# Instruction order of the retention chunk loop on the tensor, scalar and vector engines, and the cross-chunk state product in `across`

A Trainium2 kernel in raw Bass, reviewed for correctness before it was run.

## The reference

~~~python
import numpy as np
import jax
import jax.numpy as jnp
def _softmax(x, axis=-1):
    return jax.nn.softmax(x, axis=axis)
def _gelu(x):
    return jax.nn.gelu(x, approximate=True)
def _silu(x):
    return jax.nn.silu(x)
def _sigmoid(x):
    return jax.nn.sigmoid(x)
def _layernorm(x, axis=-1, eps=1e-05):
    m = jnp.mean(x, axis=axis, keepdims=True)
    v = jnp.var(x, axis=axis, keepdims=True)
    return (x - m) / jnp.sqrt(v + eps)
def _scatter_add(tgt, idx, src, axis=0):
    return tgt.at[idx].add(src)
def _segment_sum(src, seg, n):
    return jax.ops.segment_sum(src, seg, n)
kernel_name = 'mk_prb_d1_jaxref_r4_e9536c'
def setup_inputs(seed: int=0):
    np.random.seed(seed)
    _w = jnp.asarray
    def _L0_attn_setup():
        import jax, jax.numpy as jnp
        import numpy as np
        D_MODEL = 256
        N_HEADS = 16
        D_HEAD = D_MODEL // N_HEADS
        B, T = (2, 512)
        EPS = 1e-05
        key = jax.random.key(seed)
        ks = jax.random.split(key, 5)
        s = 1.0 / np.sqrt(D_MODEL)
        return {'x': jax.random.normal(ks[0], (B, T, D_MODEL), dtype=jnp.float32), 'W_q': jax.random.normal(ks[1], (D_MODEL, D_MODEL), dtype=jnp.float32) * s, 'W_k': jax.random.normal(ks[2], (D_MODEL, D_MODEL), dtype=jnp.float32) * s, 'W_v': jax.random.normal(ks[3], (D_MODEL, D_MODEL), dtype=jnp.float32) * s, 'W_o': jax.random.normal(ks[4], (D_MODEL, D_MODEL), dtype=jnp.float32) * s, 'gn_weight': jnp.ones((D_MODEL,), dtype=jnp.float32), 'gn_bias': jnp.zeros((D_MODEL,), dtype=jnp.float32)}
    _L0_attn_in = _L0_attn_setup()
    def _L0_ffn_setup():
        import jax, jax.numpy as jnp
        import numpy as np
        D, H, O, E, TOPK = (256, 1024, 256, 8, 2)
        B, L = (2, 512)
        ROUTE_SCALE = 1.0
        key = jax.random.key(seed)
        ks = jax.random.split(key, 7)
        gb = float(np.sqrt(6.0 / (E + D)))
        return {'x': jax.random.normal(ks[0], (B, L, D), dtype=jnp.float32), 'gate_w': jax.random.uniform(ks[1], (E, D), jnp.float32, -gb, gb), 'gate_b': jnp.zeros((E,), jnp.float32), 'w1': jax.random.normal(ks[2], (E, D, H), jnp.float32) * 0.02, 'b1': jnp.zeros((E, H), jnp.float32), 'w2': jax.random.normal(ks[3], (E, H, O), jnp.float32) * 0.02, 'b2': jnp.zeros((E, O), jnp.float32)}
    _L0_ffn_in = _L0_ffn_setup()
    _d = {'L0_attn_x': _L0_attn_in['x'], 'L0_attn_W_q': _L0_attn_in['W_q'], 'L0_attn_W_k': _L0_attn_in['W_k'], 'L0_attn_W_v': _L0_attn_in['W_v'], 'L0_attn_W_o': _L0_attn_in['W_o'], 'L0_attn_gn_weight': _L0_attn_in['gn_weight'], 'L0_attn_gn_bias': _L0_attn_in['gn_bias'], 'L0_ffn_gate_w': _L0_ffn_in['gate_w'], 'L0_ffn_gate_b': _L0_ffn_in['gate_b'], 'L0_ffn_w1': _L0_ffn_in['w1'], 'L0_ffn_b1': _L0_ffn_in['b1'], 'L0_ffn_w2': _L0_ffn_in['w2'], 'L0_ffn_b2': _L0_ffn_in['b2']}
    _x0 = _d['L0_attn_x']
    _d['L0_attn_x'] = jax.random.normal(jax.random.fold_in(jax.random.key(seed), 1), (4, 1024, 256), dtype=_x0.dtype)
    del _x0
    return _d
def reference(L0_attn_x, L0_attn_W_q, L0_attn_W_k, L0_attn_W_v, L0_attn_W_o, L0_attn_gn_weight, L0_attn_gn_bias, L0_ffn_gate_w, L0_ffn_gate_b, L0_ffn_w1, L0_ffn_b1, L0_ffn_w2, L0_ffn_b2):
    def _L0_attn_ref(x, W_q, W_k, W_v, W_o, gn_weight, gn_bias):
        import jax, jax.numpy as jnp
        import numpy as np
        D_MODEL = 256
        N_HEADS = 16
        D_HEAD = D_MODEL // N_HEADS
        B, T = (2, 512)
        EPS = 1e-05
        b, t, dm = x.shape
        h, dh = (N_HEADS, D_HEAD)
        gammas = 1.0 - 2.0 ** (-5.0 - jnp.arange(h, dtype=jnp.float32))
        q = (x @ W_q.T).reshape(b, t, h, dh)
        k = (x @ W_k.T).reshape(b, t, h, dh)
        v = (x @ W_v.T).reshape(b, t, h, dh)
        idx = jnp.arange(t)
        diff = idx[:, None] - idx[None, :]
        pow_ = jnp.maximum(diff, 0).astype(jnp.float32)
        decay = jnp.where(diff >= 0, gammas[:, None, None] ** pow_, 0.0)
        scale = jnp.sqrt(jnp.float32(dh))
        attn = jnp.einsum('bihd,bjhd->bhij', q, k) * decay[None] / scale
        y = jnp.einsum('bhij,bjhd->bihd', attn, v)
        mean = y.mean(axis=(1, 3), keepdims=True)
        var = y.var(axis=(1, 3), keepdims=True)
        yn = (y - mean) / jnp.sqrt(var + EPS)
        yn = yn.reshape(b, t, dm) * gn_weight + gn_bias
        return yn @ W_o.T
    def _L0_ffn_ref(x, gate_w, gate_b, w1, b1, w2, b2):
        import jax, jax.numpy as jnp
        import numpy as np
        D, H, O, E, TOPK = (256, 1024, 256, 8, 2)
        B, L = (2, 512)
        ROUTE_SCALE = 1.0
        Bb, Ll, Dd = x.shape
        N = Bb * Ll
        x_flat = x.reshape(N, Dd)
        logits = x_flat @ gate_w.T + gate_b
        probs = jax.nn.softmax(logits * ROUTE_SCALE, axis=-1)
        topk_vals, topk_idx = jax.lax.top_k(probs, TOPK)
        dense_gate = jnp.zeros((N, E), probs.dtype).at[jnp.arange(N)[:, None], topk_idx].set(topk_vals)
        h = jax.nn.relu(jnp.einsum('nd,edh->neh', x_flat, w1) + b1)
        y = jnp.einsum('neh,eho->neo', h, w2) + b2
        out_flat = jnp.einsum('ne,neo->no', dense_gate, y)
        return out_flat.reshape(Bb, Ll, O)
    x = L0_attn_x
    xn = _layernorm(x, axis=-1)
    x = x + _L0_attn_ref(xn, L0_attn_W_q, L0_attn_W_k, L0_attn_W_v, L0_attn_W_o, L0_attn_gn_weight, L0_attn_gn_bias) + _L0_ffn_ref(xn, L0_ffn_gate_w, L0_ffn_gate_b, L0_ffn_w1, L0_ffn_b1, L0_ffn_w2, L0_ffn_b2)
    return x
_drawn_inputs = setup_inputs
def setup_inputs(seed=0):
    import zlib
    import numpy as np
    out = dict(_drawn_inputs(seed))
    spreads = {'L0_attn_gn_weight': (1.0, 0.2),
     'L0_attn_gn_bias': (0.0, 0.1),
     'L0_ffn_gate_b': (0.0, 0.721),
     'L0_ffn_b1': (0.0, 0.474),
     'L0_ffn_b2': (0.0, 0.1)}
    factors = {}
    for name, (base, spread) in spreads.items():
        noise = np.random.default_rng([zlib.crc32(name.encode()), seed]).standard_normal(out[name].shape)
        drawn = base * np.exp(spread * noise) if base else spread * noise
        out[name] = jnp.asarray(drawn.astype(out[name].dtype))
    for name, factor in factors.items():
        out[name] = (out[name] * factor).astype(out[name].dtype)
    return out
~~~

## The kernel before

This version passed the check below.

Parts that the change does not touch are left out, as marked.

~~~python
from contextlib import ExitStack
import numpy as np
import concourse.bass as bass
from concourse import mybir
F32 = mybir.dt.float32
FR = mybir.dt.float32r
BF16 = mybir.dt.bfloat16
I32 = mybir.dt.int32
ALU = mybir.AluOpType
ACT = mybir.ActivationFunctionType
AX = mybir.AxisListType.X
P = 128
B, T, D = 4, 1024, 256
KC = D // P
NT = B * T // P
CB = T // P
H, DH = 16, 16
HP = P // DH
HB = 4
NB = H // HB
QH = 2
QR = QH * DH
E, F = 8, 1024
FC = F // P
SLOT = 256
SJ = SLOT // P
NS = (2 * NT * P - E) // SLOT + E
NK = NT * P // SLOT
EPS = 1e-5
GRP = 4
NG = NT // GRP
BIG = 1e30
W = D + 2
PASSES = ((0, 0), (0, 1), (1, 0))
def constants():
# ... lines 36 to 40 left out
    same = local[:, None] == local[None, :]
    decay = np.stack([same * (gam[c * HP + local] ** P)[:, None] for c in range(KC)], 1)
    keep = np.ones((P, NT + 1))
    keep[:, ::CB] = 0.0
    cols = {
# ... lines 46 to 52 left out
        "slot_rows": np.tile(np.arange(NK) * float(SLOT), (P, 1)),
        "slot_no": np.tile(np.arange(NS) * 1.0, (P, 1)),
        "pair_no": (np.arange(NT)[None, :, None] * P + i[:, None, None]).repeat(2, 2).reshape(P, -1) * 2.0
        + np.tile([0.0, 1.0], NT),
        "spare_no": 2.0 * NT * P + i[:, None] * SJ + np.arange(SJ)[None, :],
        "rank_low": np.tile(E - np.arange(E) * 1.0, (P, 1)),
# ... lines 59 to 79 left out
def build(nc, where, x, wq_t, wkv_t, wo_t, gn, gate_t, gate_b, w1, w2, b1, b2, const, out):
    xs_rows = nc.dram_tensor("xs_rows", [NS * SLOT, W], F32).ap()
    pair_rows = nc.dram_tensor("pair_rows", [2 * NT * P + SLOT, D], F32).ap()
# ... lines 83 to 86 left out
    with ExitStack() as ctx:
        def sb(name, shape, dt=F32):
            return ctx.enter_context(nc.sbuf_tensor(name, shape, dt))
        def sem(name):
            return ctx.enter_context(nc.semaphore(name))
# ... lines 92 to 105 left out
        C = {k: cst[:, a:b] for k, (a, b) in where.items()}
# ... lines 107 to 155 left out
        fr.at = diag_at + 2 * KC * F
        kq_t = fr(2, 2, 2, KC * P)
        k_r = fr(2, 2, D)
        fr.at = diag_at + 4 * KC * F
        s_r = fr(2, 2, NB, HB * P)
        state_r = fr(2, KC * P)
        def v_part(par, part, g0=0, groups=NB):
            return bass.AP(v_wide.tensor, v_wide[:, par, g0, part * DH:part * DH + 1].offset,
# ... lines 164 to 199 left out
        ps = ctx.enter_context(nc.psum_tensor("ps", [P, 8, 512], F32))
# ... lines 201 to 217 left out
        def _(sp):
# ... lines 219 to 237 left out
            def queries_to_diagonal(n, par):
                wait(sp, s["s_psum"], NB * (n - 1))
                sp.wait_ge(s["kqt_h"], n + 1)
                sp.wait_ge(s["kqt_l"], n + 1)
                for h in range(HP):
                    r = slice(h * DH, (h + 1) * DH)
                    sp.dma_start(q_diag[r, par, :, :, h % QH * P:(h % QH + 1) * P].bitcast(F32).rearrange("p s c i -> p (s c) i"),
                                 kq_t[r, par, 1].bitcast(F32).rearrange("p s (c i) -> p (s c) i", c=KC)).then_inc(s[f"q_diag{par}"], 16)
            sp.wait_ge(s["ln_xn"], 1)
            tokens_stage(0, 0)
# ... lines 248 to 326 left out
        def _(pool):
            nc.gpsimd.memset(spare_rows[:], 0.0).then_inc(s["zeroed"], 1)
            nc.gpsimd.memset(state_r.bitcast(F32), 0.0).then_inc(s["r_zero"], 1)
            for par in range(2):
                nc.gpsimd.memset(q_diag[:, par].bitcast(F32), 0.0).then_inc(s["r_zero"], 1)
# ... lines 332 to 348 left out
            def step(i, par):
# ... lines 350 to 359 left out
                if within(i - 1, NT):
                    pool.wait_ge(s["st_h"], i)
                    nc.gpsimd.tensor_tensor(state_r[:, 1], state_f.rearrange("p c i -> p (c i)"),
                                            state_r[:, 0].bitcast(F32), ALU.subtract).then_inc(s["st_l"], 1)
                if within(i + 2, NT):
                    chunk_scatter(i + 2, par)
# ... lines 366 to 376 left out
                        ys[:, j * D:(j + 1) * D], None).then_inc(s["pairs_out"], 16)
            def slot_step(sl, par):
                if within(sl + 1, NS):
                    w1_low(sl + 1, 1 - par)
                if within(sl - 1, NS):
                    rows_scatter(sl - 1, 1 - par)
            w1_low(0, 0)
            step(NT, NT % 2)
            run_steps(pool, 0, NS + 1, 2, NS - 1, slot_step)
            for q in range(NT // 2):
                pool.wait_ge(s[f"pair_in{q % 4}"], q // 4 * 16 + 16)
                nc.gpsimd.tensor_tensor(y_pair[:, q % 4, :, 0], y_pair[:, q % 4, :, 0], y_pair[:, q % 4, :, 1], ALU.add).then_inc(s["y_sum"], 1)
        @block.scalar
        def _(act):
            def ln_std(g, par):
                act.wait_ge(s["ln_var"], g + 1)
                nc.scalar.activation(std[:, par], mean_var[:, par, :, 1], ACT.Sqrt, bias=eps_col[:, 0:1]).then_inc(s["ln_std"], 1)
            def ln_copies(g, par):
                wait(act, s["ln_logit_psum"], g - 1)
                for k in range(KC):
                    act.wait_ge(s["ln_t_psum"], KC * g + k + 1)
                    nc.scalar.activation(x_grp_t[:, par, k], ps[:, 2 * par + k, :], ACT.Copy).then_inc(s["ln_t_sb"], 1)
                act.wait_ge(s["ln_xg"], g + 1)
                nc.scalar.activation(xn[:, bass.ds(g * GRP, GRP), :], x_grp[:, par], ACT.Copy).then_inc(s["ln_xn"], 1)
            def ln_logit_copy(g, par):
                act.wait_ge(s["ln_logit_psum"], g + 1)
                wait(act, s["ln_back_psum"], g - 1)
                nc.scalar.activation(logit_t[:, par], ps[0:E, 4 + par, :], ACT.Copy).then_inc(s["ln_logit_t"], 1)
            def step(g, par):
                if within(g + 1, NG):
                    ln_std(g + 1, 1 - par)
                if within(g, NG):
                    ln_copies(g, par)
                if within(g - 1, NG):
                    ln_logit_copy(g - 1, 1 - par)
            def proj_weight_high(n):
                dst, name = ((wq, "wq_in"), (wkv, "wkv_in"), (wo, "wo_in"))[n]
                act.wait_ge(s[name], 16)
                nc.scalar.activation(dst[:].rearrange("p s k n -> p s (k n)")[:, 0], w_raw[n], ACT.Copy).then_inc(s["w_split_h"], 1)
            for g in range(-1, NG + 1):
                step(g, g % 2)
                if g >= NG - 3 and g < NG:
                    proj_weight_high(g - (NG - 3))
            def w_high(k, sl, par):
                raw, parts_ = ((w1_raw, w1_r), (w2_raw, w2_r))[k]
                act.wait_ge(s[f"w{k + 1}_in{par}"], (sl - par) * 8 + 16)
                wait(act, s["ys_psum"] if k else s["h_psum"], sl - 1 if k else FC // 2 * (sl - 1))
                nc.scalar.activation(parts_[par][:, 0], raw[par], ACT.Copy).then_inc(s[f"w{k + 1}_h"], 1)
            def score_high(i, par, g):
                act.wait_ge(s["s_f"], NB * i + g + 1)
                wait(act, s["y_psum"], i - 1)
                nc.scalar.activation(s_r[:, par, 0, g], s_f[:, g], ACT.Copy).then_inc(s["s_h"], 1)
            def chunk(i, par):
                n, np_ = i + 1, 1 - par
                if within(n, NT):
                    act.wait_ge(s["kqt_psum"], n + 1)
                    wait(act, s["across_done"], n - 1)
                    nc.scalar.activation(kq_t[:, np_, :, 0], ps[:, 5, :].rearrange("p (w n) -> p w n", w=2), ACT.Copy).then_inc(s["kqt_h"], 1)
                if within(i, NT):
                    score_high(i, par, 0)
                    score_high(i, par, 1)
                if within(i + 2, NT):
                    m = i + 2
                    act.wait_ge(s["xt_psum"], m + 1)
                    wait(act, s["q_psum"], m - 1)
                    nc.scalar.activation(xt[:, par, 0], ps[:, 4, 0:256], ACT.Copy).then_inc(s["xt_h"], 1)
                if within(i, NT):
                    score_high(i, par, 2)
                    score_high(i, par, 3)
                if isinstance(i, int) and i == -2:
                    act.wait_ge(s["r_zero"], 4)
                    act.wait_ge(s["route"], 1)
                    nc.scalar.activation(rt[2], rt[1], ACT.Exp).then_inc(s["route_exp"], 1)
                if isinstance(i, int) and i == NT - 1:
                    w_high(0, 0, 0)
                if within(n, NT):
                    act.wait_ge(s["k_f"], n + 1)
                    wait(act, s["u_psum"], n - 1)
                    nc.scalar.activation(k_r[:, np_, 0], kq_f[:, np_, 0:D], ACT.Copy).then_inc(s["k_h"], 1)
                if within(i - 1, NT):
                    act.wait_ge(s["st_f"], i + 1)
                    act.wait_ge(s["across_done"], i)
                    nc.scalar.activation(state_r[:, 0], state_f.rearrange("p c i -> p (c i)"), ACT.Copy).then_inc(s["st_h"], 1)
                if within(n, NT):
                    act.wait_ge(s["v_f"], n + 1)
                    wait(act, s["y_psum"], n - 1)
                    nc.scalar.activation(v_part(np_, 0), v_f[:, np_].rearrange("p (g h d) -> p g h d", g=NB, h=HB), ACT.Copy).then_inc(s["v_h"], 1)
                if within(i - 2, NT):
                    m = i - 2
                    act.wait_ge(s["yt_psum"], m + 1)
                    nc.scalar.activation(y_t[:, bass.ds(m, 1)].rearrange("p a c i -> p (a c i)"), ps[:, 6, 0:256], ACT.Copy).then_inc(s["y_t"], 1)
                if within(i + 2, NT):
                    m = i + 2
                    act.wait_ge(s["k_f"], m + 1)
                    wait(act, s["v_l"], m - 1)
                    nc.scalar.activation(v_f[:, par], ps[:, 4, D:2 * D], ACT.Copy).then_inc(s["v_f"], 1)
            run_steps(act, -2, NT, 4, 28, chunk)
            def xs_high(sl, par):
                act.wait_ge(s["xst_psum"], sl + 1)
                wait(act, s["h_psum"], FC // 2 * sl)
                nc.scalar.activation(xs_r[:, 0], ps[:, par, :], ACT.Copy).then_inc(s["xst_h"], 1)
            def hidden(sl, par, hp):
                m = sl * (FC // 2) + hp
                act.wait_ge(s["h_psum"], m + 1)
                wait(act, s["h_l"], m - 3)
                for o in range(2):
                    last = nc.scalar.activation(h_f[hp][:, o * SLOT:(o + 1) * SLOT], ps[:, 2 + hp, o * SLOT:(o + 1) * SLOT], ACT.Relu,
                                                bias=b1_slot[:, par, 2 * hp + o:2 * hp + o + 1])
                last.then_inc(s["h_f"], 1)
            def hidden_high(sl, hp):
                act.wait_ge(s["h_f"], sl * (FC // 2) + hp + 1)
                wait(act, s["ys_psum"], sl)
                nc.scalar.activation(h_r[:, 0, hp * 2 * SLOT:(hp + 1) * 2 * SLOT], h_f[hp], ACT.Copy).then_inc(s["h_h"], 1)
            def slot_step(sl, par):
                if within(sl + 1, NS):
# ... lines 492 to 514 left out
            scale = gn_ab[:, 0].rearrange("p b h c -> p (b h) c")
            shift = gn_ab[:, 1].rearrange("p b h c -> p (b h) c")
            def norm_half(hb, par):
                for c in range(KC):
                    nc.scalar.activation(y_t[:, hb * 4:hb * 4 + 4, c], y_t[:, hb * 4:hb * 4 + 4, c], ACT.Identity,
                                         scale=scale[:, hb:hb + 1, c], bias=shift[:, hb:hb + 1, c]).then_inc(s["yn_f"], 1)
                act.wait_ge(s["yn_f"], hb * 2 + 2)
                wait(act, s["o_psum"], hb - 1)
                nc.scalar.activation(yn_r[:, par, 0].rearrange("p c (t i) -> p t c i", t=4), y_t[:, hb * 4:hb * 4 + 4],
                                     ACT.Copy).then_inc(s["yn_h"], 1)
            for hb in range(2 * B):
                norm_half(hb, hb % 2)
        @block.tensor
        def _(pe):
            pe.wait_ge(s["consts_in"], 16)
            pe.wait_ge(s["small_in"], 32)
            def parts(out_ap, lhs, rhs, start, stop, **kw):
                for n, (a, b) in enumerate(PASSES):
                    last = pe.matmul(out_ap, lhs(a), rhs(b), start=start and n == 0, stop=stop and n == 2, **kw)
                return last
            def ln_transposes(g, par):
                pe.wait_ge(s["ln_xg"], g + 1)
                wait(pe, s["ln_t_sb"], KC * (g - 1))
                for k in range(KC):
                    for t in range(GRP):
                        last = pe.transpose(ps[:, 2 * par + k, t * P:(t + 1) * P], x_grp[:, par, t, k * P:(k + 1) * P], ident)
                    last.then_inc(s["ln_t_psum"], 1)
            def ln_logits(g, par):
                pe.wait_ge(s["ln_t_sb"], KC * (g + 1))
                wait(pe, s["ln_logit_t"], g - 1)
                for k in range(KC):
                    last = pe.matmul(ps[0:E, 4 + par, :], gate_w[:, k, :], x_grp_t[:, par, k, :], start=(k == 0), stop=(k == KC - 1))
                last.then_inc(s["ln_logit_psum"], 1)
            def ln_back(g, par):
                pe.wait_ge(s["ln_logit_t"], g + 1)
                wait(pe, s["ln_logit"], g - 1)
                for t in range(GRP):
                    last = pe.transpose(ps[:, 6 + par, t * E:(t + 1) * E], logit_t[:, par, t * P:(t + 1) * P], ident[0:E, 0:E])
                last.then_inc(s["ln_back_psum"], 1)
            def ln_step(g, par):
                if within(g, NG):
                    ln_transposes(g, par)
                if within(g - 1, NG):
                    ln_logits(g - 1, 1 - par)
                if within(g - 2, NG):
                    ln_back(g - 2, par)
            for g in range(NG + 2):
                ln_step(g, g % 2)
            def x_transposes(n, par):
                pe.wait_ge(s[f"xc{par}"], (n - par) * 8 + 16)
                wait(pe, s["v_f"], n)
                for k in range(KC):
                    last = pe.transpose(ps[:, 4, k * P:(k + 1) * P], x_chunk[par][:, k * P:(k + 1) * P], ident)
                last.then_inc(s["xt_psum"], 1)
            def projections(n, par):
                pe.wait_ge(s["xt_h"], n + 1)
                pe.wait_ge(s["xt_l"], n + 1)
                for m, (a, b) in enumerate(PASSES):
                    for k in range(KC):
                        last = pe.matmul(ps[:, 4, :], xt[:, par, a, k * P:(k + 1) * P], wkv[:, b, k, :],
                                         start=(m == 0 and k == 0), stop=(m == 2 and k == KC - 1))
                last.then_inc(s["kv_psum"], 1)
                wait(pe, s["kqt_h"], n)
                wait(pe, s["kqt_l"], n)
                for m, (a, b) in enumerate(PASSES):
                    for k in range(KC):
                        last = pe.matmul(ps[:, 5, 0:D], xt[:, par, a, k * P:(k + 1) * P], wq[:, b, k, :],
                                         start=(m == 0 and k == 0), stop=(m == 2 and k == KC - 1))
                last.then_inc(s["q_psum"], 1)
            def kq_transposes(n, par):
                pe.wait_ge(s["k_f"], n + 1)
                pe.wait_ge(s["q_f"], n + 1)
                for c in range(2 * KC):
                    last = pe.transpose(ps[:, 5, c * P:(c + 1) * P], kq_f[:, par, c * P:(c + 1) * P], ident)
                last.then_inc(s["kqt_psum"], 1)
            def scores(n, par):
                pe.wait_ge(s["kqt_h"], n + 1)
                pe.wait_ge(s["kqt_l"], n + 1)
                pe.wait_ge(s[f"q_diag{par}"], (n - par) * 64 + 128)
                for c in range(KC):
                    for m, (a, b) in enumerate(PASSES):
                        for g in range(NB):
                            rows = slice(g * QR, (g + 1) * QR)
                            if c == 0 and m == 0:
                                wait(pe, s["s_f"], NB * (n - 1) + g + 1 if not isinstance(n, int) or n > 0 else 0)
                            last = pe.matmul(ps[:, g, c * QH * P:(c + 1) * QH * P], kq_t[rows, par, 0, a, c * P:(c + 1) * P],
                                             q_diag[rows, par, b, c], start=(m == 0), stop=(m == 2))
                            if c == KC - 1 and m == 2:
                                last.then_inc(s["s_psum"], 1)
            def across(n, par):
                wait(pe, s["st_h"], n)
                wait(pe, s["st_l"], n)
                wait(pe, s["y_f"], n)
                y_bank = ps[:, 7, :].rearrange("p (h s d) -> p h s d", h=H, s=2)
                for c in range(KC):
                    last = parts(y_bank[:, c * HP:(c + 1) * HP, 0], lambda a: kq_t[:, par, 1, a, c * P:(c + 1) * P],
                                 lambda b: state_r[:, b, c * P:(c + 1) * P], c == 0, False, skip_group_check=True)
                last.then_inc(s["across_done"], 1)
            def inside(n, par):
                pe.wait_ge(s["s_h"], NB * (n + 1))
                pe.wait_ge(s["s_l_pool"], 2 * (n + 1))
                pe.wait_ge(s["s_l_dve"], 2 * (n + 1))
                for h in range(H):
                    g, col = h % HP // QH, (h // HP * QH + h % QH) * P
                    for a in range(2):
                        last = pe.matmul(ps[:, 7, h // HB * P:(h // HB + 1) * P],
                                         s_r[:, par, a, g, col:col + P],
                                         v_wide[:, par, h // HB, h % HB * P:(h % HB + 1) * P], start=False,
                                         stop=(h == H - 1 and a == 1), skip_group_check=True)
                last.then_inc(s["y_psum"], 1)
            def state_sums(n, par):
                pe.wait_ge(s["k_h"], n + 1)
                pe.wait_ge(s["k_l"], n + 1)
                pe.wait_ge(s["v_h"], n + 1)
                pe.wait_ge(s["v_l"], n + 1)
                wait(pe, s["y_t"], n - 1)
                for c in range(KC):
                    last = parts(ps[:, 6, 256 + c * P:256 + (c + 1) * P], lambda a: k_r[:, par, a, c * P:(c + 1) * P],
                                 lambda b: v_part(par, b, c * HP // HB, HP // HB), c == 0, c == KC - 1, skip_group_check=True)
                last.then_inc(s["u_psum"], 1)
            def y_transposes(n, par):
                pe.wait_ge(s["y_f"], n + 1)
                wait(pe, s["y_t"], n)
                pe.wait_ge(s["st_t"], min(n + 2, NT) if isinstance(n, int) else n + 2)
                for c in range(KC):
                    last = pe.transpose(ps[:, 6, c * P:(c + 1) * P], y_f[:, par, c * P:(c + 1) * P], ident)
                last.then_inc(s["yt_psum"], 1)
            def chunk(i, par):
                if within(i + 1, NT):
                    kq_transposes(i + 1, 1 - par)
                if within(i, NT):
                    scores(i, par)
                if within(i + 2, NT):
                    x_transposes(i + 2, par)
                if within(i - 1, NT):
                    state_sums(i - 1, 1 - par)
                    inside(i - 1, 1 - par)
                if within(i - 2, NT):
                    y_transposes(i - 2, par)
                if within(i + 2, NT):
                    projections(i + 2, par)
                if within(i, NT):
                    across(i, par)
            pe.wait_ge(s["ln_logit"], NG)
            x_transposes(0, 0)
            pe.wait_ge(s["w_split_h"], 3)
            pe.wait_ge(s["w_split_l"], 3)
            projections(0, 0)
            pe.wait_ge(s["route_mask"], 1)
            pe.wait_ge(s["tables_done"], 3)
            for k in range(2):
                last = pe.matmul(ps[:, 6 + k, 0:NT * E], token_sets[:, k], mask_bf[:], start=True, stop=True)
            last.then_inc(s["route_psum"], 1)
            chunk(-1, 1)
            pe.wait_ge(s["rows_done"], 2)
            pe.wait_ge(s["r_zero"], 4)
            run_steps(pe, 0, NT, 4, 28, chunk)
            def slot_transposes(sl, par):
                pe.wait_ge(s[f"xs_in{par}"], (sl - par) * 8 + 16)
                wait(pe, s["xst_h"], sl - 1)
                wait(pe, s["xst_l"], sl - 1)
                for k in range(KC):
                    for j in range(SJ):
                        last = pe.transpose(ps[:, par, (k * SJ + j) * P:(k * SJ + j + 1) * P], xs[:, par, j, k * P:(k + 1) * P], ident)
                last.then_inc(s["xst_psum"], 1)
            def layer1(sl, par):
                pe.wait_ge(s["w1_h"], sl + 1)
                pe.wait_ge(s["w1_l"], sl + 1)
                pe.wait_ge(s["xst_h"], sl + 1)
                pe.wait_ge(s["xst_l"], sl + 1)
                for hp in range(FC // 2):
                    wait(pe, s["h_f"], (sl - 1) * (FC // 2) + hp + 1 if not isinstance(sl, int) or sl else 0)
                    for o in range(2):
                        for m, (a, b) in enumerate(PASSES):
                            for k in range(KC):
                                at = k * F + (2 * hp + o) * P
                                last = pe.matmul(ps[:, 2 + hp, o * SLOT:(o + 1) * SLOT], w1_r[par][:, a, at:at + P],
                                                 xs_r[:, b, k * SLOT:(k + 1) * SLOT],
                                                 start=(m == 0 and k == 0), stop=(m == 2 and k == KC - 1))
                    last.then_inc(s["h_psum"], 1)
            def layer2(sl, par):
                pe.wait_ge(s["w2_h"], sl + 1)
                pe.wait_ge(s["w2_l"], sl + 1)
                wait(pe, s["ys_sb"], sl - 1)
                for hc in range(FC):
                    if hc % 2 == 0:
                        pe.wait_ge(s["h_l"], sl * (FC // 2) + hc // 2 + 1)
                    for j in range(SJ):
                        at = hc * SLOT + j * P
                        last = parts(ps[:, 6 + par, j * D:(j + 1) * D], lambda a: h_r[:, a, at:at + P],
                                     lambda b: w2_r[par][:, b, hc * D:(hc + 1) * D], hc == 0 and j == 0, hc == FC - 1, skip_group_check=True)
                last.then_inc(s["ys_psum"], 1)
            def slot_step(sl, par):
                layer1(sl, par)
                if within(sl + 1, NS):
                    slot_transposes(sl + 1, 1 - par)
                layer2(sl, par)
            pe.wait_ge(s["s_f"], NT * NB)
            slot_transposes(0, 0)
            chunk(NT, NT % 2)
            chunk(NT + 1, 1 - NT % 2)
            slot_step(0, 0)
# ... lines 717 to 719 left out
            pe.matmul(ps[:, 6, 0:2 * B * KC], C["group_mean"], gn_t[:, 0:2].rearrange("p a b c -> p (a b c)"),
                      start=True, stop=True).then_inc(s["gn_avg_psum"], 1)
            pe.wait_ge(s["gn_chain"], 5)
            run_steps(pe, 2, NS, 2, NS - 1, slot_step)
            pe.wait_ge(s["ys_sb"], NS)
            def out_half(hb, par):
# ... lines 726 to 728 left out
                for t in range(4):
                    for m, (a, b) in enumerate(PASSES):
                        for k in range(KC):
                            last = pe.matmul(ps[:, par * 2 + t // 2, t % 2 * D:(t % 2 + 1) * D], yn_r[:, par, a, k, t * P:(t + 1) * P], wo[:, b, k, :],
                                             start=(m == 0 and k == 0 and t % 2 == 0), stop=(m == 2 and k == KC - 1), skip_group_check=True)
                last.then_inc(s["o_psum"], 1)
            run_steps(pe, 0, 2 * B, 2, 2 * B, out_half)
        @block.vector
        def _(dve):
# ... lines 738 to 782 left out
            V = nc.vector
# ... lines 784 to 823 left out
                chained(V.tensor_copy(before[:, 1:E], last_t[:, 0:E - 1]))
                chained(V.tensor_tensor(tokens, last_t, before, ALU.subtract))
                chained(V.tensor_tensor(rk[:], tokens.unsqueeze(2).to_broadcast([P, E, NK]),
                                        C["slot_rows"].unsqueeze(1).to_broadcast([P, E, NK]), ALU.is_gt))
                chained(V.tensor_reduce(slots, rk[:], AX, ALU.add))
                chained(V.memset(ones_e, 1.0))
                chained(V.tensor_tensor_scan(slot_end, ones_e, slots, 0.0, ALU.mult, ALU.add))
                chained(V.tensor_tensor(base, slot_end, slots, ALU.subtract))
                chained(V.scalar_tensor_tensor(base, base, float(SLOT), before, ALU.mult, ALU.subtract))
            def rows_of_tokens():
                chained(V.tensor_tensor(upto, upto, by_expert, ALU.subtract))
                chained(V.tensor_tensor(upto, upto, base.unsqueeze(2).to_broadcast([P, E, NT]), ALU.add))
                chained(V.tensor_tensor(rest, ps[:, 7, 0:NT * E].rearrange("p (t e) -> p t e", t=NT),
                                        upto.rearrange("p e t -> p t e"), ALU.add))
                for k, onehot in enumerate((first, second)):
                    chained(V.tensor_tensor(tmp, rest, onehot, ALU.mult))
                    chained(V.tensor_reduce(rs[:, 4 + k], tmp, AX, ALU.add))
                    V.tensor_copy(rows2[:, :, k], rs[:, 4 + k]).then_inc(s["rows_done"], 1)
            def experts_of_slots():
                chained(V.tensor_tensor(rse, C["slot_no"].unsqueeze(2).to_broadcast([P, NS, E]),
                                        slot_end.unsqueeze(1).to_broadcast([P, NS, E]), ALU.is_ge))
                chained(V.tensor_reduce(slot_expert[:], rse, AX, ALU.add))
                chained(V.tensor_scalar(slot_expert[:], slot_expert[:], float(E - 1), None, ALU.min))
                V.tensor_copy(expert_of[:], slot_expert[:]).then_inc(s["route_done"], 1)
            def tokens_low(m, par):
                dve.wait_ge(s["xt_h"], m + 1)
                wait(dve, s["q_psum"], m - 1)
                V.tensor_tensor(xt[:, par, 1], ps[:, 4, 0:256], xt[:, par, 0].bitcast(F32), ALU.subtract).then_inc(s["xt_l"], 1)
            def keys_and_queries(m, par):
                dve.wait_ge(s["kv_psum"], m + 1)
                wait(dve, s["k_l"], m - 1)
                wait(dve, s["kqt_psum"], m - 1)
                V.tensor_tensor(kq_f[:, par, 0:D], ps[:, 4, 0:D], C["tab_k"], ALU.mult).then_inc(s["k_f"], 1)
                dve.wait_ge(s["q_psum"], m + 1)
                V.tensor_tensor(kq_f[:, par, D:2 * D], ps[:, 5, 0:D], C["tab_q"], ALU.mult).then_inc(s["q_f"], 1)
            def transposed_low(n, par):
                dve.wait_ge(s["kqt_h"], n + 1)
                wait(dve, s["across_done"], n - 1)
                V.tensor_tensor(kq_t[:, par, :, 1], ps[:, 5, :].rearrange("p (w n) -> p w n", w=2),
                                kq_t[:, par, :, 0].bitcast(F32), ALU.subtract).then_inc(s["kqt_l"], 1)
            def values_low(n, par):
                dve.wait_ge(s["v_h"], n + 1)
                V.tensor_tensor(v_part(par, 1), v_f[:, par].rearrange("p (g h d) -> p g h d", g=NB, h=HB),
                                v_part(par, 0).bitcast(F32), ALU.subtract).then_inc(s["v_l"], 1)
            def score_low(i, par, g):
                dve.wait_ge(s["s_h"], NB * i + g + 1)
                wait(dve, s["y_psum"], i - 1)
                V.tensor_tensor(s_r[:, par, 1, g], s_f[:, g], s_r[:, par, 0, g].bitcast(F32), ALU.subtract).then_inc(s["s_l_dve"], 1)
            def masked_scores(i, g):
                dve.wait_ge(s["s_psum"], NB * i + g + 1)
                if g % 2 == 0:
                    wait(dve, s["s_l_pool"], 2 * (i - 1) + g // 2 + 1 if not isinstance(i, int) or i > 0 else 0)
                V.tensor_tensor(s_f[:, g].rearrange("p (h i) -> p h i", h=HB), ps[:, g, :].rearrange("p (h i) -> p h i", h=HB),
                                C["causal"].unsqueeze(1).to_broadcast([P, HB, P]), ALU.mult).then_inc(s["s_f"], 1)
            def new_state(m):
                dve.wait_ge(s["u_psum"], m + 1)
                dve.wait_ge(s["st_f"], m + 1)
                V.tensor_tensor(state_t, ps[:, 6, 256:512].rearrange("p (c i) -> p c i", c=KC), state_f, ALU.add).then_inc(s["st_t"], 1)
                dve.wait_ge(s["st_t"], m + 1)
                wait(dve, s["st_h"], m)
                wait(dve, s["st_l"], m)
                V.scalar_tensor_tensor(state_f, state_t, C["keep"][:, bass.ds(m + 1, 1)], decay, ALU.mult, ALU.mult).then_inc(s["st_f"], 1)
            def output_stats(m):
                dve.wait_ge(s["y_t"], m + 1)
                for c in range(KC):
                    V.bn_stats(y_stats[:, c, bass.ds(m, 1)].rearrange("p a k -> p (a k)"),
                               y_t[:, bass.ds(m, 1), c].rearrange("p a i -> p (a i)")).then_inc(s["y_stats"], 1)
            def output_sum(m, par):
                dve.wait_ge(s["y_psum"], m + 1)
                wait(dve, s["yt_psum"], m - 1)
                V.tensor_reduce(y_f[:, par].rearrange("p (h d) -> p h d", h=H),
                                ps[:, 7, :].rearrange("p (h s d) -> p h d s", h=H, s=2), AX, ALU.add).then_inc(s["y_f"], 1)
            def chunk(i, par):
                if within(i + 1, NT):
                    transposed_low(i + 1, 1 - par)
                if within(i, NT):
                    for g in range(NB):
                        masked_scores(i, g)
                if within(i + 2, NT):
                    tokens_low(i + 2, par)
                if within(i, NT):
                    score_low(i, par, 1)
                if within(i - 1, NT):
                    new_state(i - 1)
                if within(i, NT):
                    score_low(i, par, 3)
                if within(i - 3, NT):
                    output_stats(i - 3)
                if within(i - 1, NT):
                    output_sum(i - 1, 1 - par)
                if within(i + 1, NT):
                    values_low(i + 1, 1 - par)
                if within(i + 2, NT):
                    keys_and_queries(i + 2, par)
            shifted_logits()
            tokens_low(0, 0)
            first_expert()
            second_expert()
            keys_and_queries(0, 0)
            slots_of_experts()
            transposed_low(0, 0)
            gate_values()
            tokens_low(1, 1)
            rows_of_tokens()
            values_low(0, 0)
            keys_and_queries(1, 1)
            experts_of_slots()
            dve.wait_ge(s["ln_xn"], NG)
            V.memset(state_f, 0.0).then_inc(s["st_f"], 1)
            run_steps(dve, 0, NT, 4, 28, chunk)
            def xs_low(sl, par):
                dve.wait_ge(s["xst_h"], sl + 1)
                wait(dve, s["h_psum"], FC // 2 * sl)
                V.tensor_tensor(xs_r[:, 1], ps[:, par, :], xs_r[:, 0].bitcast(F32), ALU.subtract).then_inc(s["xst_l"], 1)
            def ys_gated(sl, par):
                dve.wait_ge(s["ys_psum"], sl + 1)
                dve.wait_ge(s[f"bias_in{par}"], (sl - par) * 16 + 32)
                wait(dve, s["pairs_out"], 32 * sl)
                V.tensor_tensor(ys.rearrange("p (j d) -> p j d", j=SJ), ps[:, 6 + par, :].rearrange("p (j d) -> p j d", j=SJ),
                                b2_slot[:, par].unsqueeze(1).to_broadcast([P, SJ, D]), ALU.add).then_inc(s["ys_sum"], 1)
                dve.wait_ge(s["ys_sum"], sl + 1)
                dve.wait_ge(s["pair_slot"], sl + 1)
                for j in range(SJ):
                    last = V.tensor_scalar(ys[:, j * D:(j + 1) * D], ys[:, j * D:(j + 1) * D], gate_slot[:, par, j:j + 1], None, ALU.mult)
                last.then_inc(s["ys_sb"], 1)
            def pair_copy(sl, par):
                dve.wait_ge(s[f"xs_in{par}"], (sl - par) * 8 + 16)
                wait(dve, s["pairs_out"], 32 * (sl - 1))
                V.tensor_copy(gate_slot[:, par], xs[:, par, :, D + 1])
                V.tensor_copy(pair_slot[:, par], xs[:, par, :, D]).then_inc(s["pair_slot"], 1)
            def w2_low(sl, par):
                dve.wait_ge(s["w2_h"], sl + 1)
                V.tensor_tensor(w2_r[par][:, 1], w2_raw[par], w2_r[par][:, 0].bitcast(F32), ALU.subtract).then_inc(s["w2_l"], 1)
            def slot_step(sl, par):
                if within(sl - 1, NS):
                    ys_gated(sl - 1, 1 - par)
                for hp in range(FC // 2):
                    m = sl * (FC // 2) + hp
# ... lines 962 to 1025 left out
def kernel(L0_attn_x, L0_attn_W_q, L0_attn_W_k, L0_attn_W_v, L0_attn_W_o, L0_attn_gn_weight, L0_attn_gn_bias,
# ... lines 1027 to 1046 left out
    arrays = {k: np.ascontiguousarray(v) for k, v in arrays.items()}
    nc = bacc.Bacc("TRN2", target_bir_lowering=False, num_devices=1)
    args = {k: nc.dram_tensor(k, v.shape, mybir.dt.from_np(v.dtype), kind="ExternalInput").ap() for k, v in arrays.items()}
    out = nc.dram_tensor("out", (B, T, D), F32, kind="ExternalOutput").ap()
# ... lines 1051 to 1054 left out
~~~

## The change

The chunk loop now puts work on the current chunk's scores ahead of preparation for the next chunk. TensorE issues `scores(i)` before `kq_transposes(i + 1)`, ScalarE makes the first two high score parts before copying the next transposes, and VectorE masks scores before `transposed_low(i + 1)`. In `across`, one 256-column matmul multiplies the high query part by the high and low state halves together, and a 128-column matmul adds low query times high state. This uses the two column halves per head that `output_sum` already adds, so each half of the model width takes two matmuls instead of three.

~~~diff
--- before.py
+++ after.py
@@ -427,15 +427,15 @@
                 wait(act, s["y_psum"], i - 1)
                 nc.scalar.activation(s_r[:, par, 0, g], s_f[:, g], ACT.Copy).then_inc(s["s_h"], 1)
             def chunk(i, par):
                 n, np_ = i + 1, 1 - par
+                if within(i, NT):
+                    score_high(i, par, 0)
+                    score_high(i, par, 1)
                 if within(n, NT):
                     act.wait_ge(s["kqt_psum"], n + 1)
                     wait(act, s["across_done"], n - 1)
                     nc.scalar.activation(kq_t[:, np_, :, 0], ps[:, 5, :].rearrange("p (w n) -> p w n", w=2), ACT.Copy).then_inc(s["kqt_h"], 1)
-                if within(i, NT):
-                    score_high(i, par, 0)
-                    score_high(i, par, 1)
                 if within(i + 2, NT):
                     m = i + 2
                     act.wait_ge(s["xt_psum"], m + 1)
                     wait(act, s["q_psum"], m - 1)
@@ -565,16 +565,17 @@
                 wait(pe, s["v_f"], n)
                 for k in range(KC):
                     last = pe.transpose(ps[:, 4, k * P:(k + 1) * P], x_chunk[par][:, k * P:(k + 1) * P], ident)
                 last.then_inc(s["xt_psum"], 1)
-            def projections(n, par):
+            def key_value_projection(n, par):
                 pe.wait_ge(s["xt_h"], n + 1)
                 pe.wait_ge(s["xt_l"], n + 1)
                 for m, (a, b) in enumerate(PASSES):
                     for k in range(KC):
                         last = pe.matmul(ps[:, 4, :], xt[:, par, a, k * P:(k + 1) * P], wkv[:, b, k, :],
                                          start=(m == 0 and k == 0), stop=(m == 2 and k == KC - 1))
                 last.then_inc(s["kv_psum"], 1)
+            def query_projection(n, par):
                 wait(pe, s["kqt_h"], n)
                 wait(pe, s["kqt_l"], n)
                 for m, (a, b) in enumerate(PASSES):
                     for k in range(KC):
@@ -606,10 +607,13 @@
                 wait(pe, s["st_l"], n)
                 wait(pe, s["y_f"], n)
                 y_bank = ps[:, 7, :].rearrange("p (h s d) -> p h s d", h=H, s=2)
                 for c in range(KC):
-                    last = parts(y_bank[:, c * HP:(c + 1) * HP, 0], lambda a: kq_t[:, par, 1, a, c * P:(c + 1) * P],
-                                 lambda b: state_r[:, b, c * P:(c + 1) * P], c == 0, False, skip_group_check=True)
+                    heads = y_bank[:, c * HP:(c + 1) * HP]
+                    both = state_r[:, :, c * P:(c + 1) * P].rearrange("p s (h d) -> p h s d", h=HP)
+                    pe.matmul(heads, kq_t[:, par, 1, 0, c * P:(c + 1) * P], both, start=(c == 0), stop=False, skip_group_check=True)
+                    last = pe.matmul(heads[:, :, 0], kq_t[:, par, 1, 1, c * P:(c + 1) * P], state_r[:, 0, c * P:(c + 1) * P],
+                                     start=False, stop=False, skip_group_check=True)
                 last.then_inc(s["across_done"], 1)
             def inside(n, par):
                 pe.wait_ge(s["s_h"], NB * (n + 1))
                 pe.wait_ge(s["s_l_pool"], 2 * (n + 1))
@@ -639,28 +643,30 @@
                 for c in range(KC):
                     last = pe.transpose(ps[:, 6, c * P:(c + 1) * P], y_f[:, par, c * P:(c + 1) * P], ident)
                 last.then_inc(s["yt_psum"], 1)
             def chunk(i, par):
+                if within(i, NT):
+                    scores(i, par)
                 if within(i + 1, NT):
                     kq_transposes(i + 1, 1 - par)
-                if within(i, NT):
-                    scores(i, par)
                 if within(i + 2, NT):
                     x_transposes(i + 2, par)
                 if within(i - 1, NT):
                     state_sums(i - 1, 1 - par)
                     inside(i - 1, 1 - par)
                 if within(i - 2, NT):
                     y_transposes(i - 2, par)
                 if within(i + 2, NT):
-                    projections(i + 2, par)
+                    key_value_projection(i + 2, par)
+                    query_projection(i + 2, par)
                 if within(i, NT):
                     across(i, par)
             pe.wait_ge(s["ln_logit"], NG)
             x_transposes(0, 0)
             pe.wait_ge(s["w_split_h"], 3)
             pe.wait_ge(s["w_split_l"], 3)
-            projections(0, 0)
+            key_value_projection(0, 0)
+            query_projection(0, 0)
             pe.wait_ge(s["route_mask"], 1)
             pe.wait_ge(s["tables_done"], 3)
             for k in range(2):
                 last = pe.matmul(ps[:, 6 + k, 0:NT * E], token_sets[:, k], mask_bf[:], start=True, stop=True)
@@ -874,12 +880,13 @@
                 if g % 2 == 0:
                     wait(dve, s["s_l_pool"], 2 * (i - 1) + g // 2 + 1 if not isinstance(i, int) or i > 0 else 0)
                 V.tensor_tensor(s_f[:, g].rearrange("p (h i) -> p h i", h=HB), ps[:, g, :].rearrange("p (h i) -> p h i", h=HB),
                                 C["causal"].unsqueeze(1).to_broadcast([P, HB, P]), ALU.mult).then_inc(s["s_f"], 1)
-            def new_state(m):
+            def state_sum(m):
                 dve.wait_ge(s["u_psum"], m + 1)
                 dve.wait_ge(s["st_f"], m + 1)
                 V.tensor_tensor(state_t, ps[:, 6, 256:512].rearrange("p (c i) -> p c i", c=KC), state_f, ALU.add).then_inc(s["st_t"], 1)
+            def new_state(m):
                 dve.wait_ge(s["st_t"], m + 1)
                 wait(dve, s["st_h"], m)
                 wait(dve, s["st_l"], m)
                 V.scalar_tensor_tensor(state_f, state_t, C["keep"][:, bass.ds(m + 1, 1)], decay, ALU.mult, ALU.mult).then_inc(s["st_f"], 1)
@@ -893,18 +900,19 @@
                 wait(dve, s["yt_psum"], m - 1)
                 V.tensor_reduce(y_f[:, par].rearrange("p (h d) -> p h d", h=H),
                                 ps[:, 7, :].rearrange("p (h s d) -> p h d s", h=H, s=2), AX, ALU.add).then_inc(s["y_f"], 1)
             def chunk(i, par):
-                if within(i + 1, NT):
-                    transposed_low(i + 1, 1 - par)
                 if within(i, NT):
                     for g in range(NB):
                         masked_scores(i, g)
+                if within(i + 1, NT):
+                    transposed_low(i + 1, 1 - par)
                 if within(i + 2, NT):
                     tokens_low(i + 2, par)
                 if within(i, NT):
                     score_low(i, par, 1)
                 if within(i - 1, NT):
+                    state_sum(i - 1)
                     new_state(i - 1)
                 if within(i, NT):
                     score_low(i, par, 3)
                 if within(i - 3, NT):
~~~

## The check

The check is the build for the chip, then a run in the instruction-level simulator with its race detector on. The run must end, and the outputs must be finite and agree with the reference within bounds. The ways it can end:

A. it passes
B. a data race: two accesses to the same memory (SBUF, PSUM or DRAM) that nothing orders, a PSUM bank conflict among them
C. a semaphore race: a wait that different increments can meet, or an increment or clear that is not ordered with a wait and can change what the wait sees
D. deadlock or hang: instructions wait on each other for ever, whether the build finds the cycle, the simulator stops, or the run times out
E. NaN or inf turns up in an output or on the way
F. wrong values: finite, but they differ from the reference by more than the check allows
G. a read of memory that was never written or still holds another tile's data, or an access out of bounds
H. the build refuses the kernel: no space, an operand or instruction that the hardware rules do not allow, or a check of the builder such as low-precision accumulation
I. the chip stops the program with an error

## The review, before the run

**Accumulation in bank 7 (`across`, `inside`, `output_sum`).**
- `heads` is [128, 8, 2, 16], which is 256 contiguous columns. `both` is [128, 8, 2, 16] with steps 16, 256, 1. The element order agrees: s=0 takes high×high and s=1 takes high×low.
- The second matmul adds low×high into s=0. These are the three products of `PASSES`, and `output_sum` reduces over `s`.
- The Trainium skill's PSUM page says a starting matmul clears the written bits of the whole bank for the quadrants it writes, and that a later non-starting matmul overwrites where a bit is clear and adds where it is set.
- For c=0 the start writes columns 0–255. For c=1, `start=False` meets clear bits and overwrites columns 256–511. The low×high matmul and all of `inside` then add. No second start occurs in the group.
- The s=1 columns, formerly first written by `inside`, now hold a finite product. For chunk 0, Pool's memset of all `state_r` is waited for with `pe.wait_ge(s["r_zero"], 4)`.
- Reuse of bank 7 is held by `wait(pe, s["y_f"], n)`. The earlier routing read is held by `rows_done` ≥ 2.

**Operand legality.** Three free dimensions on a float32r moving operand already occur in `state_sums` through `v_part`. The output stays inside one bank.

**Deadlock.**
- `scores(i)` needs `kqt_h`, `kqt_l` ≥ i+1, the `q_diag` DMA for i, and `s_f` of chunk i-1. All come from trip i-1.
- ScalarE's `score_high(i, 0/1)` needs `masked_scores(i)`, which needs only `scores(i)` and Pool's previous trip.
- `kqt_h(i+1)` then needs `kq_transposes(i+1)` and `across(i-1)`. `transposed_low` follows it, then `query_projection(i+2)`.
- `y_transposes(i-2)` waits for `st_t` ≥ i. VectorE reaches `state_sum(i-1)` after the masks, `transposed_low`, `tokens_low` and `score_low(i, 1)`, whose TensorE inputs are all issued earlier in trip i.
- `across(i)` waits for `st_h`, `st_l` and `y_f` at i, produced in trip i without `across(i)`. No cycle appears.

**Bank 5.** `kq_transposes(i+1)` follows `query_projection(i+1)`, which waited for both readers of the old transposes, and it waits for `q_f` itself. The swap with `scores` does not weaken this.

**Banks 0–3.** `scores` keeps its per-bank wait on `s_f`. Before chunk 0, the LN readers are closed by `ln_logits` waiting on `ln_t_sb`.

**Banks 4 and 6.** Their order and waits are unchanged. `state_sum` and `new_state` are split but adjacent, and the `st_t` wait remains.

**`kq_t`, `q_diag`, `s_r`.** Writers of `kq_t` still wait for `across_done` ≥ i, which also follows `scores(i-1)` on TensorE. `q_diag` is reloaded only after `s_psum` shows `scores(n-2)` done. `s_r` is held by `y_psum`.

**`s_f`, the least trusted place.**
- Even groups wait for `s_l_pool`. For odd groups, `score_low(i-1, g)` waited for `s_h`, which closes ScalarE's read. The remaining pair is VectorE's own read in `score_low(i-1, g)` and its later write in `masked_scores(i, g)`.
- The old order also covered this through `k_f` → `kq_transposes` → `kqt_h`.
- For i ≥ 2 it is still covered: `across(i-1)` waits for `st_h` ≥ i-1, hence `new_state(i-2)`, which follows `score_low(i-1, 1)`. Its wait for `y_f` ≥ i-1 follows `score_low(i-1, 3)`.
- For i = 1 those counts are zero, so only program order on one in-order engine remains. It is write-after-read, with other VectorE work between the two, so in-order reads precede the write. A detector demanding a semaphore even here would object.

**Semaphore counts.** Each moved block keeps its increments and wait values, and no semaphore gains a second incrementer. At i = NT-1 there is no next chunk to transpose, so the handover to the expert phase keeps its order.

**Numerics.** The same three products are summed in fp32 in a slightly different order.

Chances: A 0.82, B 0.08, C 0.01, D 0.03, E 0.01, F 0.02, G 0.01, H 0.02, I 0.00.

Forecast: A.

## The result

The version failed with a data race.

~~~text
RaceCondition: Single-core race (core 0)
WRITE(arena_f) without proper synchronization with prior op READ(arena_f) which is DVE instruction #178, but this WRITE is only synchronized with DVE instructions through #177.
Prior Instruction I-4209 : DVE TensorTensor wait:S[s_h]>=2 out=[dt.float32r@arena_r_set+15872:[[22016, 128], [1, 512]]] in=[dt.float32@arena_f_set+2048:[[12352, 128], [1, 512]], dt.float32@arena_r_set+13824:[[22016, 128], [1, 512]]] op=AluOpType.subtract  update:S[s_l_dve]++1
Current Instruction I-4224 : DVE TensorTensor wait:S[s_psum]>=6 out=[dt.float32@arena_f_set+2048:[[12352, 128], [1, 512]]] in=[dt.float32@ps_set+512:[[4096, 128], [1, 512]], dt.float32@cst_set+128:[[1314, 128], [0, 4], [1, 128]]] op=AluOpType.mult  update:S[s_f]++1
~~~

## The repair

A later version passed the same check. Against the failing version:

~~~diff
--- before.py
+++ after.py
@@ -871,20 +871,20 @@
                 dve.wait_ge(s["v_h"], n + 1)
                 V.tensor_tensor(v_part(par, 1), v_f[:, par].rearrange("p (g h d) -> p g h d", g=NB, h=HB),
                                 v_part(par, 0).bitcast(F32), ALU.subtract).then_inc(s["v_l"], 1)
             def score_low(i, par, g):
                 dve.wait_ge(s["s_h"], NB * i + g + 1)
                 wait(dve, s["y_psum"], i - 1)
                 V.tensor_tensor(s_r[:, par, 1, g], s_f[:, g], s_r[:, par, 0, g].bitcast(F32), ALU.subtract).then_inc(s["s_l_dve"], 1)
             def masked_scores(i, g):
                 dve.wait_ge(s["s_psum"], NB * i + g + 1)
-                if g % 2 == 0:
-                    wait(dve, s["s_l_pool"], 2 * (i - 1) + g // 2 + 1 if not isinstance(i, int) or i > 0 else 0)
+                low = s["s_l_pool"] if g % 2 == 0 else s["s_l_dve"]
+                wait(dve, low, 2 * (i - 1) + g // 2 + 1 if not isinstance(i, int) or i > 0 else 0)
                 V.tensor_tensor(s_f[:, g].rearrange("p (h i) -> p h i", h=HB), ps[:, g, :].rearrange("p (h i) -> p h i", h=HB),
                                 C["causal"].unsqueeze(1).to_broadcast([P, HB, P]), ALU.mult).then_inc(s["s_f"], 1)
             def state_sum(m):
                 dve.wait_ge(s["u_psum"], m + 1)
                 dve.wait_ge(s["st_f"], m + 1)
                 V.tensor_tensor(state_t, ps[:, 6, 256:512].rearrange("p (c i) -> p c i", c=KC), state_f, ALU.add).then_inc(s["st_t"], 1)
             def new_state(m):
                 dve.wait_ge(s["st_t"], m + 1)
                 wait(dve, s["st_h"], m)
~~~

## Why

**The pair.** The prior instruction waits for `S[s_h]>=2` and updates `s_l_dve`. In `score_low`, `NB * i + g + 1` is 2 for i = 0, g = 1, so this is `score_low(0, 1)` reading `s_f[:, 1]`.

The current instruction waits for `S[s_psum]>=6` and updates `s_f`. In `masked_scores` the same expression is 6 for i = 1, g = 1, so this is `masked_scores(1, 1)` writing `s_f[:, 1]`. It is a write after a read, both on VectorE. The version waited for `s_l_pool` on even groups only; odd groups had no wait on their own engine's read.

**How the old order hid it.** The end of VectorE's trip 0 is `keys_and_queries(2, ...)`, which comes after both `score_low` calls and raises `k_f` and `q_f` to 3. `kq_transposes(2)` waits for both. Two paths then led to the write in trip 1:
- On TensorE, `scores(1)` stood after `kq_transposes(2)`, so `s_psum` carried the order.
- On VectorE, `transposed_low(2)` stood before the masks and waited for `kqt_h` at 3, which ScalarE raises after `kq_transposes(2)`.

The change moved `scores` ahead of `kq_transposes` and the masks ahead of `transposed_low`, so both paths went at once. By the code, either move alone would have left one path (not run).

**What remained in trip 1.** `scores(1)` follows TensorE's trip 0. There `key_value_projection(2, ...)` waits for `xt_l` at 3, which `tokens_low(2)` raises, and `query_projection(2, ...)` waits for `kqt_l` at 2. In the new VectorE order `tokens_low(2)` stands directly before `score_low(0, 1)`. That fits the message: ordered through #177, the read being #178. The mapping of #177 to `tokens_low(2)` is inferred from code order.

`across(0)` adds nothing, because its wait counts are zero. From i = 2 on, `across(i - 1)` waits for `st_h` and `y_f` at i - 1. Those counts need `new_state(i - 2)` and `output_sum(i - 2)`, which follow `score_low(i - 1, 1)` and `score_low(i - 1, 3)` respectively. By that reading trip 1 is the exposed one.

**The repair.** These lines remove the fault:

`low = s["s_l_pool"] if g % 2 == 0 else s["s_l_dve"]`
`wait(dve, low, 2 * (i - 1) + g // 2 + 1 if not isinstance(i, int) or i > 0 else 0)`

VectorE raises `s_l_dve` twice per chunk, for g = 1 and then g = 3. For i = 1 the waits are 1 for g = 1 and 2 for g = 3, exactly the two reads of chunk 0. In general 2(i - 1) + 1 and 2(i - 1) + 2 name the matching reads of the chunk before. Both reads stand earlier in the same queue, so the wait cannot close a cycle. Even groups keep their former wait and value. This is a real order between read and write, so it is a cure in the checker's terms and no mere silencing.

**What has nothing to do with it.** The repair leaves the `across` rewrite, the ScalarE reordering, the split of the projections and the split of `state_sum` from `new_state` as they were, and that version passed.

**Not settled.** The report names only g = 1. The code gives `masked_scores(1, 3)` the same gap, but no run shows it flagged.

## On a chip

Probably only the checker objects. By the code, five VectorE instructions stand between the read and the write (`score_low(0, 3)`, `values_low(1)`, the two of `keys_and_queries(2)`, and `masked_scores(1, 0)`), and the Trainium skill's VectorE page says the next instruction normally waits for the pipe to empty, though it adds that one which is not held starts earlier. That page measures same-engine data hazards without a semaphore only for a read after a write, and there one intervening instruction was enough; it gives no measurement for a write after a read.

## The review in hindsight

The review found the exact pair and the exact trip, then forecast A with B at 0.08. The step that misled the forecast is "so only program order on one in-order engine remains. It is write-after-read, with other VectorE work between the two, so in-order reads precede the write." It answered whether a chip would return wrong data, while the check includes a race detector, and the forecast leaned on the detector accepting queue order on one engine. The next sentence, "A detector demanding a semaphore even here would object", states the actual outcome, which was given no more than 0.08.

The code offered a hint. VectorE waits on its own semaphores elsewhere, as in `dve.wait_ge(s["st_f"], m + 1)` inside `state_sum`, which orders the rewrite of `state_t` after `new_state` has read it, besides the read of `state_f`. The read of `state_f` needs an order after its write in any case, so that wait is a hint, and no proof, that queue order was not to be relied on for a write after a read.

The review had also noticed that the old order covered the pair "through `k_f` → `kq_transposes` → `kqt_h`". Having seen that the change removed this cover with nothing in its place for i = 1, it should have made B the leading letter.

## What to carry to other kernels

When instructions are reordered, list the orderings that the old sequence gave for free through chains of other engines' semaphores, and check that each buffer reuse still has a wait. Do this for reads and writes on the same engine too: this race detector did not accept program order on VectorE as ordering a write after a read. Work out the first trips separately, because waits with a count of zero order nothing there even when later trips are covered. A direct wait on the reader's own semaphore, as in the repair here, does not lean on the order of other engines, but its count has to be checked again if the reads themselves are moved.
